# A change to a kernel

A Trainium2 kernel in raw Bass. Each change is traced through the code before it is run; then its result is given, and at the end why.

## The inputs

From the reference program:

~~~python
kernel_name = 'mk_recurrent_d1_jaxref_r8_95ae8a'
_drawn_inputs = setup_inputs
def setup_inputs(seed: int=0):
    np.random.seed(seed)
    _w = jnp.asarray
    def _L0_attn_setup():
        import jax, jax.numpy as jnp
        import numpy as np
        D_MODEL, N_HEADS, LATENT, ROPE = (512, 128, 64, 64)
        HEAD_DIM = D_MODEL // N_HEADS
        B, S = (2, 128)
        key = jax.random.key(seed)
        ks = jax.random.split(key, 9)
        def w(k, i, o):
            return jax.random.normal(k, (i, o), dtype=jnp.float32) * (1.0 / np.sqrt(i))
        return {'x': jax.random.normal(ks[0], (B, S, D_MODEL), dtype=jnp.float32), 'Wq_down': w(ks[1], D_MODEL, LATENT), 'Wq_up': w(ks[2], LATENT, N_HEADS * HEAD_DIM), 'Wq_rope': w(ks[3], D_MODEL, N_HEADS * ROPE), 'Wkv_down': w(ks[4], D_MODEL, LATENT), 'Wk_up': w(ks[5], LATENT, N_HEADS * HEAD_DIM), 'Wv_up': w(ks[6], LATENT, N_HEADS * HEAD_DIM), 'Wk_rope': w(ks[7], D_MODEL, ROPE), 'Wo': w(ks[8], N_HEADS * HEAD_DIM, D_MODEL)}
    _L0_attn_in = _L0_attn_setup()
    def _L0_ffn_setup():
        import jax, jax.numpy as jnp
        import numpy as np
        LORA_SCALING = 1.0 / 2.0
        def _qlora_linear(x, wq, A, B):
            w = jnp.tile(wq, (1, 4))
            base = x @ w.T
            lora = x @ A.T @ B.T
            return base + lora * LORA_SCALING
        key = jax.random.key(seed)
        ks = jax.random.split(key, 10)
        d, h, r = (512, 1376, 2)
        return {'x': jax.random.normal(ks[0], (16, 1, d), dtype=jnp.float32), 'w1q': jax.random.normal(ks[1], (h, d // 4), dtype=jnp.float32) * 0.02, 'a1': jax.random.normal(ks[2], (r, d), dtype=jnp.float32) * 0.02, 'b1': jax.random.normal(ks[3], (h, r), dtype=jnp.float32) * 0.02, 'w3q': jax.random.normal(ks[4], (h, d // 4), dtype=jnp.float32) * 0.02, 'a3': jax.random.normal(ks[5], (r, d), dtype=jnp.float32) * 0.02, 'b3': jax.random.normal(ks[6], (h, r), dtype=jnp.float32) * 0.02, 'w2q': jax.random.normal(ks[7], (d, h // 4), dtype=jnp.float32) * 0.02, 'a2': jax.random.normal(ks[8], (r, h), dtype=jnp.float32) * 0.02, 'b2': jax.random.normal(ks[9], (d, r), dtype=jnp.float32) * 0.02}
    _L0_ffn_in = _L0_ffn_setup()
    _d = {'L0_attn_x': _L0_attn_in['x'], 'L0_attn_Wq_down': _L0_attn_in['Wq_down'], 'L0_attn_Wq_up': _L0_attn_in['Wq_up'], 'L0_attn_Wq_rope': _L0_attn_in['Wq_rope'], 'L0_attn_Wkv_down': _L0_attn_in['Wkv_down'], 'L0_attn_Wk_up': _L0_attn_in['Wk_up'], 'L0_attn_Wv_up': _L0_attn_in['Wv_up'], 'L0_attn_Wk_rope': _L0_attn_in['Wk_rope'], 'L0_attn_Wo': _L0_attn_in['Wo'], 'L0_ffn_w1q': _L0_ffn_in['w1q'], 'L0_ffn_a1': _L0_ffn_in['a1'], 'L0_ffn_b1': _L0_ffn_in['b1'], 'L0_ffn_w3q': _L0_ffn_in['w3q'], 'L0_ffn_a3': _L0_ffn_in['a3'], 'L0_ffn_b3': _L0_ffn_in['b3'], 'L0_ffn_w2q': _L0_ffn_in['w2q'], 'L0_ffn_a2': _L0_ffn_in['a2'], 'L0_ffn_b2': _L0_ffn_in['b2']}
    _x0 = _d['L0_attn_x']
    _d['L0_attn_x'] = jax.random.normal(jax.random.fold_in(jax.random.key(seed), 1), (8, 256, 512), dtype=_x0.dtype)
    del _x0
    return _d
def setup_inputs(seed=0):
    import zlib
    import numpy as np
    out = dict(_drawn_inputs(seed))
    spreads = {}
    factors = {}
    for name, (base, spread) in spreads.items():
        noise = np.random.default_rng([zlib.crc32(name.encode()), seed]).standard_normal(out[name].shape)
        drawn = base * np.exp(spread * noise) if base else spread * noise
        out[name] = jnp.asarray(drawn.astype(out[name].dtype))
    for name, factor in factors.items():
        out[name] = (out[name] * factor).astype(out[name].dtype)
    return out
~~~

## The kernel

This version passes the check below. Parts that the changes do not touch are left out, as marked.

~~~python
import concourse.bass as bass
from concourse import mybir
# ... lines 3 to 8 stand in the diff
B, S, D = 8, 256, 512
T = B * S
H, HD, LAT, ROPE = 128, 4, 64, 64
KD = D // 128
GH, SH = 16, 4
G, NS = H // GH, GH // SH
PH = 2
G2 = H // (PH * NS)
NBP = B // 2
NT = G2 * NBP
SCALE = float(HD + ROPE) ** -0.5
FF = 1376
RANK = 2
FB = FF // 4
FR = [128, 128, FB - 256]
CH = 512
NC = T // CH
NE = 13
# ... lines 27 to 33 stand in the diff
        if offset:
            ctx.enter_context(nc.sbuf_tensor(f"below_{tensors[0][0]}", [128, offset // 4], F32))
        return [ctx.enter_context(nc.sbuf_tensor(name, shape, dt)) for name, shape, dt in tensors]
# ... lines 37 to 47 left out
        self.ct_lo, self.w_ready = ct_lo, w_ready
        self.proj_done = sem("proj_done")
        self.ct_in = [sem(f"ct_in{s}") for s in range(NS)]
        self.st_done = sem("st_done")
        self.av_done = sem("av_done")
        self.o_evac = sem("o_evac")
        self.o_stored = sem("o_stored")
# ... lines 55 to 57 left out
def hold(eng, passed, semaphore, value):
    eng.wait_ge(semaphore, value)
    eng.sem_inc(passed, 1)
def wait(eng, semaphore, value):
    if not (isinstance(value, int) and value <= 0):
        eng.wait_ge(semaphore, value)
def load_w(sp, w_stage, wq_rope, g, s, w_staged):
    sp.dma_start(w_stage[:, s % 2, :, :],
                 wq_rope[bass.ds(g // 2, 1), s].rearrange("o p (k a n) -> (o p) k a n", k=KD, a=2)
                 [:, :, bass.ds(g % 2, 1), :].rearrange("p k a n -> p k (a n)")).then_inc(w_staged[s % 2], 16)
def tiles_stored(eng, stored, tiles):
    for i in range(NST):
        uses = [u // NST + 1 for u in tiles if u % NST == i]
        if uses:
            eng.wait_ge(stored[i], 16 * max(uses))
def load_c(sp, c_dram, c_in, g, bp, c_loaded):
# ... lines 74 to 90 stand in the diff
    top = ExitStack()
    with top:
        def sb(ctx, name, shape, dt=F32):
            return ctx.enter_context(nc.sbuf_tensor(name, shape, dt))
        def sem(name):
            return top.enter_context(nc.semaphore(name))
        passed = sem("passed")
        stored = [sem(f"tile_stored{i}") for i in range(NST)]
        c_loaded = sem("c_loaded")
        ct_hi = sem("ct_hi")
        ct_lo = sem("ct_lo")
        ct_copy = sem("ct_copy")
        w_staged = [sem(f"w_staged{s}") for s in range(2)]
        w_hi = sem("w_hi")
        w_ready = sem("w_ready")
        pre = PreambleSemaphores(sem)
        at_sems = AttentionSemaphores(sem, ct_lo, w_ready)
        lora_raw, = region(nc, AT_KX, ("lora_raw", [64, T], F32))
        xs_sum, mk, own = region(nc, AT_P + 4 * NST * CH, ("xs_sum", [128, 2, CH // 128, 128], F32), ("mk", [128, 8], F32),
# ... lines 110 to 115 stand in the diff
            xl = sb(room, "xl", [128, KD, T], F32R)
            probs = sb(room, "probs", [128, NS, 2, 2, PH * S])
            w_stage = sb(room, "w_stage", [128, 2, KD, PH * ROPE])
            wh = sb(room, "wh", [128, NS, KD, PH * ROPE], F32R)
# ... lines 120 to 122 left out
            ident = sb(room, "ident", [128, 128])
            kc = sb(room, "kc", [128, T], F32R)
            krlh = sb(room, "krlh", [128, T], F32R)
            c_in = sb(room, "c_in", [128, CH])
            first = project_inputs(nc, sb, sem, passed, x_tok, wq_down, wkv_down, wk_rope, a1T, a3T, wv_up, wq_up, wk_up, v_dram, c_dram, s_dram,
# ... lines 128 to 134 stand in the diff
        block = top.enter_context(nc.Block())
# ... lines 136 to 165 left out
def project_inputs(nc, sb, sem, passed, x_tok, wq_down, wkv_down, wk_rope, a1T, a3T, wv_up, wq_up, wk_up, v_dram, c_dram, s_dram,
                   xh, xl, kc, krlh, c_in, ident, w_stage, wh, wl, wq_rope, w_staged, w_hi, w_ready, probs, stage,
                   stored, c_loaded, ct_hi, ct_lo, ct_copy, lora_raw, pre, mk, own, xn_even, xs_sum):
    NTL = CH // 128
    krh = kc[0:64, :]
    x_in = probs[:, :, :, :, :].rearrange("p a b c n -> p (a b c n)").rearrange("p (t d) -> p t d", d=D)
    ctx = ExitStack()
    with ctx:
# ... lines 174 to 180 left out
        cs = sb(ctx, "cs", [128, 2, CH], F32R)
# ... lines 182 to 480 left out
        def tensor(pe):
# ... lines 482 to 509 left out
            for c in range(NC):
# ... lines 511 to 515 left out
                wait(pe, pre.lora_raw_done, c)
# ... lines 517 to 521 left out
                for n in range(NE if c + 1 < NC else LATE[1][0]):
                    if n % 2 == 1 and n < 2 * NTL and c + 1 < NC:
                        transpose(c + 1, n // 2)
# ... lines 525 to 531 stand in the diff
    with ctx:
        slot1 = sb(ctx, "slot1", [128, NS, PH, 2, S], F32R)
        slot2 = sb(ctx, "slot2", [128, NS, PH, 2, S], F32R)
# ... lines 535 to 545 stand in the diff
        sx = ctx.enter_context(nc.psum_tensor("sx", [128, 2, 512], F32))
        pj = ctx.enter_context(nc.psum_tensor("pj", [128, 2 * S], F32))
        ob = ctx.enter_context(nc.psum_tensor("ob", [128, 2, S], F32))
        def bank(k):
            return ob[:, :, :].rearrange("p a n -> p (a n)") if k % 2 else pj[:, :]
# ... lines 551 to 556 stand in the diff
        s2_done = sem("s2_done")
        k_ready = at_sems.k_ready
        ct_in = at_sems.ct_in
# ... lines 560 to 563 left out
        mrow_ready = sem("mrow_ready")
# ... lines 565 to 570 stand in the diff
        o_evac = at_sems.o_evac
        o_stored = at_sems.o_stored
        class At:
            def __init__(self, g, first, last):
                self.g, self.first, self.last = g, first, last
            def live(self, k):
                return (k >= 0 or not self.first) and (k < STEPS or not self.last)
            def step(self, k):
# ... lines 579 to 584 stand in the diff
                body(at, k)
                head(eng, k)
            with eng.Fori(1, G2 - 1) as g:
# ... lines 588 to 594 left out
        def load_content(sp, at, k, heads=PH):
# ... lines 596 to 616 left out
        def sync(sp, head, tail):
# ... lines 618 to 622 left out
            def load_v(at, k):
# ... lines 624 to 628 left out
                sp.dma_start(v_it[:, bp % 2, :, :],
                             v_dram[bp * CH:(bp + 1) * CH, bass.ds(at.g * (PH * NS * HD), PH * NS * HD)]
                             .rearrange("(n p) d -> p n d", p=128)).then_inc(v_loaded, 16)
            def next_content(at, k):
# ... lines 633 to 635 left out
                load_c(sp, c_dram, c_in, at.g if bp else at.g + 1, bp, c_loaded)
            def store_o(at, k):
                bp = (k // NS) % NBP
                g = at.g if k >= 0 else at.g - 1
# ... lines 640 to 647 stand in the diff
            def body(at, k):
                if k % 2 and at.live(k - 3) and not (at.last and k > STEPS):
                    max_rows(at, k - 3)
                if at.live(k) and k < STEPS:
# ... lines 652 to 673 left out
        def gpsimd(pool, head, tail):
# ... lines 675 to 677 left out
            def body(at, k):
                s, u = k % NS, at.step(k)
                if at.live(k) and k < STEPS:
# ... lines 681 to 690 left out
                    if s == 2 and at.live(k + 2):
                        hold(pool, passed, k_ready, u + 1)
                        copies(k // NS + 1, at.turn(k) + 1)
# ... lines 694 to 713 stand in the diff
                for i in (1, 3):
                    nc.gpsimd.tensor_copy(c[:, i, :], c[:, 0, :]).then_inc(ct_copy, 1)
# ... lines 716 to 726 stand in the diff
                pads(s)
            pool.wait_ge(slot_zeroed, 2)
            pool.wait_ge(k1_filled, 2)
            pool.wait_ge(pre.krh_done, NC)
            groups(pool, body, head, tail)
        def scalar(act, head, tail):
            def content_hi(parity, t):
                act.wait_ge(c_loaded, 32 * (t + 1))
                nc.scalar.activation(content[parity % 2][:, 0, :], c_in[64:128, :], ACT.Copy).then_inc(ct_hi, 1)
            def body(at, k):
# ... lines 737 to 763 left out
                if at.live(k - 4) and k - 4 < STEPS:
                    exponentials(at, k - 4, 0)
                    if ending and k == STEPS + 1:
                        max_row(at, k - 3, sx[0:16, 0, 0:128])
                        p = (k - 3) // 2
                        act.wait_ge(mrow_ready, at.g * (STEPS // 2) + p + 1)
# ... lines 770 to 782 stand in the diff
                    refill(at.g, 3)
# ... lines 784 to 796 stand in the diff
            groups(act, body, head, tail)
        def vector(dve, head, tail):
            def content_lo(parity, t):
                c = content[parity % 2]
                dve.wait_ge(ct_hi, t + 1)
                nc.vector.tensor_tensor(c[:, 2, :], c_in[64:128, :], c[:, 0, :], ALU.subtract).then_inc(ct_lo, 1)
# ... lines 803 to 808 left out
            def body(at, k):
                if at.live(k - 2) and k - 2 < STEPS:
                    maxima(at, k - 2, 1)
                if at.live(k - 1) and k <= STEPS:
                    s = (k - 1) % NS
                    for e in range(PH):
                        dve.wait_ge(qh_done, 2 * at.step(k) + e - 1)
                        nc.vector.tensor_tensor(slot2[64:128, s, e, :, :],
                                                bank(k - 1)[64 * e:64 * e + 64, :].rearrange("p (a n) -> p a n", a=2),
# ... lines 818 to 824 stand in the diff
                        if at.last:
                            tail(dve, k, True)
# ... lines 827 to 832 stand in the diff
                s, v = k % NS, at.step(k)
# ... lines 834 to 853 stand in the diff
                if k % NS and k < 3 * NS and (k > NS or not at.first):
                    pe.wait_ge(o_evac, at.turn(k))
                if at.first and k == 0:
                    last = nc.tensor.transpose(row, mx[:, 0, :].bitcast(F32), ident[:, :])
                else:
                    if at.first and k == 2:
                        pe.wait_ge(unit_ready, 1)
                    last = nc.tensor.matmul(row, mx[:, (k // 2) % 2, :], unit[:, :], start=True, stop=True)
                last.then_inc(mt_done, 1)
# ... lines 863 to 868 stand in the diff
                        pe.wait_ge(pre.krh_copied, 16 * NC)
                    pe.wait_ge(mrow_in[s // 2], 16 * (at.turn(k) + 1))
                if at.live(k - 1):
                    pe.wait_ge(exp_done, 2 * v - 1 + kt)
# ... lines 873 to 928 left out
            def turn(at, k):
                for i in range(NS):
                    values(at, k + i, 0 if i else NS)
# ... lines 932 to 952 left out
def finish(nc, sb, at_sems, passed, sem, x_tok, xh, xl, lora, lora_raw, mk, ident, stored, s_dram, o_dram, r_dram, wo, w1qT, b1T, w3qT, b3T,
           w2qT, a2T, b2T, out_tok):
    NR = len(FR)
    NI = CH // 128
    MT = 11
# ... lines 958 to 960 left out
    x_raw_h, = region(nc, 0, ("x_raw_h", [128, KD, T], F32))
    a2, = region(nc, AT_A2, ("a2", [128, NR, 4, 32], F32))
    lora_hi, = region(nc, AT_CIN, ("lora_hi", [64, CH], F32R))
    den1 = [region(nc, at, (f"den1_{n}", [128, CH], F32))[0] for n, at in enumerate((AT_CIN, AT_KC + NR * CH * 4))]
    b13, b13_hi = region(nc, AT_W, ("b13", [128, 768], F32R), ("b13_hi", [128, 256], F32R))
    b13_raw, = region(nc, AT_W, ("b13_raw", [128, 768], F32))
    den, num = region(nc, AT_W + 4096, ("den", [128, KD, CH], F32), ("num", [128, KD, CH], F32))
    s_raw, sh = region(nc, AT_P, ("s_raw", [128, T], F32), ("sh", [128, T], F32R))
    sl, = region(nc, AT_P, ("sl", [128, T], F32R))
# ... lines 970 to 975 stand in the diff
# ... lines 976 to 987 left out
    with banks:
        up1, ap0, ap1, yp0, gp1, up0, gp0, zp = [
            banks.enter_context(nc.psum_tensor(name, [128, CH], F32))
# ... lines 991 to 1000 left out
    s_loaded = [sem(f"s_loaded{c}") for c in range(NC)]
    sh_done = sem("sh_done")
    sl_done = sem("sl_done")
# ... lines 1004 to 1020 left out
    den_loaded = sem("den_loaded")
    recip = sem("recip")
# ... lines 1023 to 1028 stand in the diff
    ol_done = sem("ol_done")
# ... lines 1030 to 1034 left out
    zh_done = sem("zh_done")
    z_done = sem("z_done")
# ... lines 1037 to 1045 left out
    def starting(c):
        return c == 0
    def ending(c):
        return c == NC - 1
# ... lines 1050 to 1057 stand in the diff
        for kt in range(KD):
            sp.dma_start(den[:, kt, :], r_dram[c % 2, 32 * kt:32 * kt + 32, :].unsqueeze(1).broadcast_to([32, HD, CH])
                         ).then_inc(den_spread, 16)
# ... lines 1061 to 1076 stand in the diff
            r = 32 * (2 * w + half)
# ... lines 1078 to 1082 left out
            for j in (0, 2) if half == 0 else (1,):
                lo = 3 * FB + 256 + 32 * j
                sp.dma_start(b13_rows[:, j // 2, 352:352 + PIECE[j]], src[:, lo:lo + PIECE[j]]
                             .unsqueeze(0).broadcast_to([LR // RANK, RANK, PIECE[j]])).then_inc(b_loaded, 16)
        if k in (5, 9):
# ... lines 1088 to 1093 left out
                         src[:, 3 * FB + 256:3 * FB + 320].rearrange("p (j f) -> p j f", j=2)).then_inc(w13_loaded[w], 16)
# ... lines 1095 to 1101 stand in the diff
            store_recip(sp, 0)
# ... lines 1103 to 1109 stand in the diff
                             a2T.rearrange("(j p) n -> p j n", j=4)[128 * r:128 * r + FR[r], :, :]).then_inc(a2_loaded, 16)
# ... lines 1111 to 1114 left out
        if k in (11, 13):
            sp.wait_ge(ab2_zero, 2)
            for j in range(2):
                row = 32 * (j + k - 11)
                sp.dma_start(b2_raw[row:row + 3 * RANK], blocks(b2T).unsqueeze(0).broadcast_to([3, RANK, 4, 128])).then_inc(b2_loaded, 16)
        if k == 16:
            sp.wait_ge(at_sems.proj_done, projected(15))
            load_num(sp, 0)
            for landed in at_sems.ct_in:
                sp.wait_ge(landed, 48 * NT)
            for row in (0, 32):
                sp.dma_start(lora[64 + row:64 + row + LR, :].bitcast(F32), lora[row:row + LR, :].bitcast(F32)).then_inc(lora_copied, 16)
# ... lines 1127 to 1139 stand in the diff
                sp.dma_start(xt[:, i % 2, :], x_tok[:, c * NI + i, :]).then_inc(xt_loaded[i % 2], 16)
            wait(sp, res_done, c * NI)
            load_xt(0)
            load_xt(1)
            if c + 1 < NC:
# ... lines 1145 to 1147 left out
                if c + 2 < NC:
# ... lines 1149 to 1154 stand in the diff
                        hs = slice(half * (CH // 2), (half + 1) * (CH // 2))
# ... lines 1156 to 1162 left out
                if i == 1 and c + 2 < NC:
                    sp.wait_ge(recip, c + 3)
# ... lines 1165 to 1171 stand in the diff
            sp.wait_ge(out_stored[i], 16 * (NC * NI // 2 + i))
    def pool_tail(pool, k):
        if k == 1:
            pool.wait_ge(at_sems.w_ready, NS * G2)
            nc.gpsimd.memset(b13_raw[:, :], 0.0).then_inc(b_zero, 1)
        if k in (4, 8):
# ... lines 1178 to 1184 stand in the diff
            pool.wait_ge(a2_loaded, 16 * NR)
# ... lines 1186 to 1197 stand in the diff
                if ending(c) and i == NI - 1:
                    break
# ... lines 1200 to 1214 stand in the diff
    def act_tail(act, k, waiting=False):
        if waiting:
            if k == 16:
                weight_o_hi(act, 1)
                act.wait_ge(w2_loaded, 16 * NR)
                for r in range(NR):
                    nc.scalar.activation(blocks(w2h[0:FR[r], r, :]), w2_raw[r][0:FR[r]], ACT.Copy).then_inc(w2_hi, 1)
                act.wait_ge(b2_loaded, 16 * 4)
# ... lines 1223 to 1228 stand in the diff
            wait(act, b_done, i)
            nc.scalar.activation(b13_hi[:, :], b13_raw[:, 256 * i:256 * i + 256], ACT.Copy, scale=0.5).then_inc(b_hi_done, 1)
        if k in (8, 12):
            w = k // 4 - 2
            act.wait_ge(w13_loaded[w], 48)
            for j in (0, 2):
                nc.scalar.activation(weight(xh, w)[:, j:j + 2, :], weight(x_raw, w)[:, j:j + 2, :],
                                     ACT.Copy).then_inc(w13_hi, 1)
# ... lines 1237 to 1278 left out
    def vector_head(dve, k, waiting=False):
        if waiting and k in (8, 12):
            for c in (0, 1) if k == 8 else (2, 3):
                cs = slice(c * CH, (c + 1) * CH)
                wait(dve, lora_done, c)
                nc.vector.tensor_copy(lora_hi[:, :], lora_raw[:, cs]).then_inc(lora_hi_done, 1)
# ... lines 1285 to 1292 stand in the diff
        nc.vector.tensor_tensor(wol[:, j:j + 2, :], wo_raw[:, j:j + 2, :], woh[:, j:j + 2, :],
# ... lines 1294 to 1299 stand in the diff
            if k == 16:
                weight_o_lo(dve, 0)
            return
        if k in (11, 14, 17):
            i = k // 3 - 3
            cs = slice(256 * i, 256 * i + 256)
            dve.wait_ge(b_hi_done, i + 1)
            nc.vector.tensor_scalar(b13_raw[:, cs], b13_raw[:, cs], mk[:, 2:3], None, ALU.mult).then_inc(b_masked, 1)
# ... lines 1308 to 1330 left out
    def vector_rest(dve):
# ... lines 1332 to 1362 left out
        def chunk(c):
# ... lines 1364 to 1388 left out
            wait(dve, z_done, c)
# ... lines 1390 to 1395 stand in the diff
                if ending(c) and i == NI - 1:
# ... lines 1397 to 1400 left out
                if i < 2:
                    wait(dve, out_stored[i % 2], 16 * (c * (NI // 2)))
# ... lines 1403 to 1414 left out
        cs = slice(c * CH, (c + 1) * CH)
# ... lines 1416 to 1432 left out
    def tensor_rest(pe):
# ... lines 1434 to 1532 left out
        for c in range(NC):
# ... lines 1534 to 1540 stand in the diff
def kernel(**inputs):
# ... lines 1542 to 1555 left out
        elif name in ("Wq_up", "Wk_up"):
# ... lines 1557 to 1569 left out
~~~

## The check

Each version is built for the chip and then run in the instruction-level simulator with its race detector on. The run must end, and the outputs must be finite and agree with the reference within bounds. A version can fail by a data race, a semaphore race, a deadlock, NaN or inf, wrong values, a read of memory that it has not written, or a refusal by the build. The simulator fills memory that was never written with NaN and refuses most reads of bytes that still belong to an earlier tile.

## Change 1, to the kernel above

~~~diff
--- before.py
+++ after.py
@@ -3,6 +3,8 @@
 from contextlib import ExitStack
 F32 = mybir.dt.float32
 F32R = mybir.dt.float32r
+F16 = mybir.dt.float16
+BF16 = mybir.dt.bfloat16
 ALU = mybir.AluOpType
 ACT = mybir.ActivationFunctionType
 AX = mybir.AxisListType
@@ -27,7 +29,11 @@
 NST = 6
 EPS = 1e-5
 LATE = {1: (8, 9), 2: (10, 11), 3: (12,)}
-AT_PROBS, AT_W, AT_P, AT_KC, AT_CIN, AT_SLOTS, AT_KX, AT_A2 = 65536, 98304, 118784, 136192, 152576, 154624, 195584, 211200
+AT_PROBS, AT_W, AT_P, AT_KC, AT_CIN, AT_SLOTS, AT_KX, AT_A2 = 65536, 98304, 118784, 136192, 152576, 154624, 195584, 210336
+SPLIT_FROM = 2 * NS
+ROWS = 32
+NV, NL = 2 * HD + 2, 6 * HD + 2
+SHIFT = 46.0
 def region(nc, offset, *tensors):
     ctx = ExitStack()
     with ctx:
@@ -74,17 +80,12 @@
     for a in range(2):
         sp.dma_start(c_in[64 + 32 * a:96 + 32 * a, :],
                      c_dram[a, bass.ds(32 * g, 32), bp * CH:(bp + 1) * CH]).then_inc(c_loaded, 16)
-def load_attention(sp, o_dram, dst, n, c, loaded):
-    for kt in range(KD):
-        sp.dma_start(dst[:, kt, :],
-                     o_dram[4 * kt:4 * kt + 4, :, bass.ds(c * CH, CH)]
-                     .rearrange("g (e r) n -> (g e) r n", e=PH)[:, 16 * n:16 * n + 16, :]).then_inc(loaded, 16)
 def attn_ffn_layer(nc, x, wq_down, wq_up, wq_rope, wkv_down, wk_up, wv_up, wk_rope, wo,
                    w1qT, a1T, b1T, w3qT, a3T, b3T, w2qT, a2T, b2T, out):
     v_dram = nc.dram_tensor("v_scratch", [T, H * HD], F32, kind="Internal").ap()
     c_dram = nc.dram_tensor("c_scratch", [2, H * HD, T], F32, kind="Internal").ap()
     s_dram = nc.dram_tensor("s_scratch", [128, T], F32, kind="Internal").ap()
-    o_dram = nc.dram_tensor("o_scratch", [G2, 64, T], F32, kind="Internal").ap()
+    o_dram = nc.dram_tensor("o_scratch", [G2, PH, 2, ROWS, T], F32, kind="Internal").ap()
     r_dram = nc.dram_tensor("r_scratch", [2, H, CH], F32, kind="Internal").ap()
     x_tok = x.rearrange("b s d -> (b s) d").rearrange("(n p) d -> p n d", p=128)
     out_tok = out.rearrange("b s d -> (b s) d").rearrange("(n p) d -> p n d", p=128)
@@ -110,6 +111,8 @@
                                  ("own", [128, 2], F32))
         xn_even, = region(nc, AT_KX + 4 * T, ("xn_even", [128, CH // 128, D], F32))
         unit, = region(nc, AT_KC - 512, ("unit", [128, 128], F32R))
+        pf, = region(nc, AT_P, ("pf", [128, 4, 2, PH * S], F32))
+        pw, = region(nc, AT_PROBS, ("pw", [128, NS, 2, 2, 2, PH * S], F16))
         room = ExitStack()
         with room:
             xh = sb(room, "xh", [128, KD, T], F32R)
@@ -128,7 +131,7 @@
                            xh, xl, kc, krlh, c_in, ident, w_stage, wh, wl, wq_rope, w_staged, w_hi, w_ready, probs, stage,
                            stored, c_loaded, ct_hi, ct_lo, ct_copy, lora_raw, pre, mk, own, xn_even, xs_sum)
             parts = attention(nc, sb, sem, at_sems, passed, xh, xl, kc, krlh, c_in, probs, w_stage, wh, wl, wq_rope,
-                              w_staged, w_hi, w_ready, ident, unit, v_dram, c_dram, o_dram, stored, c_loaded, ct_hi, ct_lo,
+                              w_staged, w_hi, w_ready, ident, unit, pf, pw, v_dram, c_dram, o_dram, stored, c_loaded, ct_hi, ct_lo,
                               ct_copy, pre, *first[5:])
         ends = finish(nc, sb, at_sems, passed, sem, x_tok, xh, xl, parts[5], lora_raw, mk, ident, stored, s_dram, o_dram, r_dram, wo, w1qT, b1T, w3qT,
                       b3T, w2qT, a2T, b2T, out_tok)
@@ -525,7 +528,7 @@
                     raise_up(pe, c, n)
         return sync, gpsimd, scalar, vector, tensor, store_tile, empty_tile, raise_up
 def attention(nc, sb, sem, at_sems, passed, xh, xl, kc, krlh, c_in, probs, w_stage, wh, wl, wq_rope, w_staged, w_hi,
-              w_ready, ident, unit, v_dram, c_dram, o_dram, stored, c_loaded, ct_hi, ct_lo, ct_copy, pre, store_tile, empty_tile, raise_up):
+              w_ready, ident, unit, pf, pw, v_dram, c_dram, o_dram, stored, c_loaded, ct_hi, ct_lo, ct_copy, pre, store_tile, empty_tile, raise_up):
     KC = 64 + 3 * HD * PH
     STEPS = NBP * NS
     ctx = ExitStack()
@@ -535,11 +538,13 @@
         k1 = sb(ctx, "k1", [128, NS, 2, S], F32R)
         kx = sb(ctx, "kx", [128, T], F32R)
         v_it = sb(ctx, "v_it", [128, 2, 4, PH * NS * HD])
-        vx = sb(ctx, "vx", [128, NS, 4, PH, 32])
+        va0 = sb(ctx, "va0", [128, NS, 2, PH, NL])
+        va1 = sb(ctx, "va1", [128, NS, 2, PH, NV])
         mx = sb(ctx, "mx", [128, 2, 16], F32R)
         mrow = sb(ctx, "mrow", [16, 2, 128], F32R)
-        o_sb = sb(ctx, "o_sb", [128, S])
+        o_sb = sb(ctx, "o_sb", [128, 2, S])
         warm = sb(ctx, "warm", [128, 8])
+        vb = sb(ctx, "vb", [128, NS, 4, PH, NL], BF16)
         content = [c[64:128, :].rearrange("p (i n) -> p i n", i=4) for c in (kc, kx)]
         krh = kc[0:64, :]
         st = ctx.enter_context(nc.psum_tensor("st", [128, 2, 2, PH * S], F32))
@@ -551,6 +556,7 @@
         slot_zeroed = sem("slot_zeroed")
         k1_filled = sem("k1_filled")
         vx_filled = sem("vx_filled")
+        FILLS = 3 * (NS + 1)
         proj_done = at_sems.proj_done
         qh_done = sem("qh_done")
         ql_done = at_sems.ql_done
@@ -565,6 +571,9 @@
         mrow_in = at_sems.mrow_in
         st_done = at_sems.st_done
         exp_done = sem("exp_done")
+        hi_done = sem("hi_done")
+        lo_done = [sem(f"lo_done{kt}") for kt in range(2)]
+        v_step = sem("v_step")
         v_loaded = sem("v_loaded")
         vx_ready = sem("vx_ready")
         av_done = at_sems.av_done
@@ -579,6 +588,10 @@
                 return self.g * STEPS + k
             def turn(self, k):
                 return self.g * NBP + k // NS
+            def split(self, k):
+                return k < 0 if self.last else k >= SPLIT_FROM or not self.first
+            def parts(self, k):
+                return self.step(k) - SPLIT_FROM + 1
         def groups(eng, body, head, tail):
             at = At(0, True, False)
             for k in range(STEPS):
@@ -640,8 +653,9 @@
                 hold(sp, passed, o_evac, at.turn(k) + 1)
                 for h in range(2):
                     b = 2 * bp + h
-                    sp.dma_start(o_dram[bass.ds(g, 1), :, b * S:(b + 1) * S].rearrange("a p n -> (a p) n"),
-                                 o_sb[64 * h:64 * h + 64, :]).then_inc(o_stored, 16)
+                    for q in range(2):
+                        sp.dma_start(o_dram[bass.ds(g, 1), :, q, :, b * S:(b + 1) * S].rearrange("a e p n -> (a e) p n"),
+                                     o_sb[64 * h:64 * h + 64, q, :]).then_inc(o_stored, 16)
             def stage_w(g, s, ready):
                 hold(sp, passed, w_ready, ready)
                 load_w(sp, w_stage, wq_rope, g, s, w_staged)
@@ -694,20 +708,53 @@
                         hold(pool, passed, ct_copy, 2 * at.turn(k) + 4)
                 if at.live(k - 4) and k - 4 < STEPS:
                     kk = k - 4
-                    if at.live(kk - NS):
-                        hold(pool, passed, av_done, u - 7)
-                    elif kk == 0:
-                        pool.wait_ge(vx_filled, NS + 1)
-                    if s == 0:
-                        hold(pool, passed, v_loaded, 16 * (at.turn(kk) + 1))
-                    nc.gpsimd.tensor_copy(
-                        vx[:, s, :, :, 4 * s:4 * s + 4],
-                        v_it[:, (kk // NS) % 2].rearrange("p n (e s r) -> p n e s r", e=PH, s=NS)[:, :, :, s, :]
-                    ).then_inc(vx_ready, 1)
+                    if at.split(kk):
+                        if s == 1:
+                            planes(at, kk - 1)
+                    else:
+                        whole(at, kk)
+                if at.live(k - 1) and k <= STEPS:
+                    hold(pool, passed, qh_done, 2 * u)
+                    nc.gpsimd.tensor_copy(slot2[0:64, (k - 1) % NS], slot1[0:64, (k - 1) % NS]).then_inc(s2_done, 1)
+                if at.live(k - 4) and at.split(k - 4):
+                    hold(pool, passed, hi_done, 2 * at.parts(k - 4) - 1)
+                    nc.gpsimd.tensor_tensor(pw[:, s, 0, 1], pf[:, 2 * (k % 2)], pw[:, s, 0, 0],
+                                            ALU.subtract).then_inc(lo_done[0], 1)
                 if k in (13, 14, 15) and not at.last:
                     refill(at.g + 1, k - 13)
                 if k == 0 and not at.first:
                     refill(at.g, 3)
+            def whole(at, k):
+                s, u = k % NS, at.step(k)
+                if at.live(k - NS):
+                    hold(pool, passed, av_done, u - 3)
+                elif k == 0:
+                    pool.wait_ge(vx_filled, FILLS)
+                if s == 0:
+                    hold(pool, passed, v_loaded, 16 * (at.turn(k) + 1))
+                v = [v_it[:, (k // NS) % 2].rearrange("p (h t) (e s r) -> p t h e s r", t=2, e=PH, s=NS)[:, t, :, :, s, :]
+                     for t in range(2)]
+                lo = HD * (s % 2)
+                nc.gpsimd.tensor_copy(va0[:, s, :, :, lo:lo + HD], v[0])
+                nc.gpsimd.tensor_copy(va1[:, s, :, :, lo:lo + HD], v[1]).then_inc(vx_ready, 1)
+            def planes(at, k):
+                first = 8 * (at.turn(k) - SPLIT_FROM // NS)
+                hold(pool, passed, v_loaded, 16 * (at.turn(k) + 1))
+                hold(pool, passed, av_done, at.step(k))
+                left = v_it[:, (k // NS) % 2].rearrange("p n (e a b r) -> p b a n e r", e=PH, a=2, b=2)
+                kept = vb[:, :, :, :, :].rearrange("p (a b) n e c -> p b a n e c", b=2)
+                for n, at_col in enumerate((0, NV, NV + 2 * HD)):
+                    for b in range(2):
+                        lo = at_col + HD * b
+                        ins = nc.gpsimd.tensor_copy(kept[:, b, :, :, :, lo:lo + HD], left[:, b])
+                        ins.then_inc(v_step if n < 2 else vx_ready, 1 if n < 2 else 2)
+                    if n < 2:
+                        hold(pool, passed, v_step, first + 4 * n + 2)
+                        for b in range(2):
+                            lo = at_col + HD * b
+                            nc.gpsimd.tensor_tensor(left[:, b], left[:, b], kept[:, b, :, :, :, lo:lo + HD],
+                                                    ALU.subtract).then_inc(v_step, 1)
+                        hold(pool, passed, v_step, first + 4 * n + 4)
             def copies(parity, t):
                 c = content[parity % 2]
                 hold(pool, passed, ct_hi, t + 1)
@@ -716,11 +763,15 @@
             def refill(g, s):
                 hold(pool, passed, w_hi, g * NS + s + 1)
                 nc.gpsimd.tensor_tensor(wl[:, s], w_stage[:, s % 2], wh[:, s], ALU.subtract).then_inc(w_ready, 1)
-            nc.gpsimd.memset(vx[:, :, :, :, :], 0.0).then_inc(vx_filled, 1)
-            pool.wait_ge(vx_filled, 1)
-            for s in range(NS):
-                nc.gpsimd.memset(vx[:, s, :, :, 16 + 4 * s:20 + 4 * s], 1.0).then_inc(vx_filled, 1)
-            pool.wait_ge(vx_filled, NS + 1)
+            stationary = (va0, va1, vb)
+            for t in stationary:
+                nc.gpsimd.memset(t[:, :, :, :, :], 0.0).then_inc(vx_filled, 1)
+            pool.wait_ge(vx_filled, 3)
+            for t in stationary:
+                for s in range(NS):
+                    one = 2 * HD + s % 2
+                    nc.gpsimd.memset(t[:, s, :, :, one:one + 1], 1.0).then_inc(vx_filled, 1)
+            pool.wait_ge(vx_filled, FILLS)
             pool.wait_ge(pre.kr_done, NC)
             pool.wait_ge(pre.xn_ready, T // 128)
             for s in range(2):
@@ -770,13 +821,15 @@
                         act.dma_start(slot1[KC:KC + 1, 2 * (p % 2):2 * (p % 2) + 2, :, :, :].bitcast(F32),
                                       mrow[:, p % 2, :].bitcast(F32)).then_inc(mrow_in[p % 2], 16)
                     exponentials(at, k - 4, 1)
+                    if at.split(k - 4):
+                        rounded(at, k - 4)
                 if s == (2 if at.first and k < NS else 0) and k < STEPS and at.live(k + NS):
                     content_hi(k // NS + 1, at.turn(k) + 1)
                 if s == 0 and at.live(k - 5):
                     act.wait_ge(av_done, at.step(k) - 4)
                     if at.live(k - 5 - NS):
-                        act.wait_ge(o_stored, 32 * at.turn(k - 5))
-                    nc.scalar.activation(o_sb[:, :], ob[:, 0, :], ACT.Copy).then_inc(o_evac, 1)
+                        act.wait_ge(o_stored, 64 * at.turn(k - 5))
+                    nc.scalar.activation(o_sb[:, :, :], ob[:, :, :], ACT.Copy).then_inc(o_evac, 1)
                 if k in (13, 14, 15) and not at.last:
                     refill(at.g + 1, k - 13)
                 if k == 0 and not at.first:
@@ -784,13 +837,27 @@
             def max_row(at, k, row):
                 p = k // 2
                 act.wait_ge(mt_done, at.g * (STEPS // 2) + p + 1)
-                nc.scalar.activation(mrow[:, p % 2, :], row, ACT.Copy).then_inc(mrow_ready, 1)
+                nc.scalar.activation(mrow[:, p % 2, :], row, ACT.Copy, bias=-SHIFT).then_inc(mrow_ready, 1)
             def exponentials(at, k, kt):
                 v = at.step(k)
-                if kt == 0 and at.live(k - NS):
-                    act.wait_ge(av_done, v - 3)
+                if at.split(k):
+                    dst = pf[:, 2 * (k % 2) + kt]
+                    if at.first and k == SPLIT_FROM:
+                        tiles_stored(act, stored, range(NC * NE))
+                    if not at.first or k >= SPLIT_FROM + 2:
+                        act.wait_ge(lo_done[kt], at.parts(k) - 2)
+                else:
+                    dst = probs[:, k % NS, kt]
+                    if kt == 0 and at.live(k - NS):
+                        act.wait_ge(av_done, v - 3)
                 act.wait_ge(st_done, 2 * v + kt + 1)
-                nc.scalar.activation(probs[:, k % NS, kt], st[:, kt], ACT.Exp, scale=SCALE).then_inc(exp_done, 1)
+                nc.scalar.activation(dst, st[:, kt], ACT.Exp, scale=SCALE).then_inc(exp_done, 1)
+            def rounded(at, k):
+                v = at.step(k)
+                act.wait_ge(av_done, v - 3)
+                for kt in range(2):
+                    act.wait_ge(exp_done, 2 * v + kt + 1)
+                    nc.scalar.activation(pw[:, k % NS, kt, 0], pf[:, 2 * (k % 2) + kt], ACT.Copy).then_inc(hi_done, 1)
             def refill(g, s):
                 act.wait_ge(w_staged[s % 2], 32 * g + 16 * (s // 2) + 16)
                 nc.scalar.activation(wh[:, s], w_stage[:, s % 2], ACT.Copy).then_inc(w_hi, 1)
@@ -818,7 +885,6 @@
                                                 slot1[0:64, s, e, :, :], ALU.subtract).then_inc(ql_done, 1)
                     if k % NS:
                         maxima(at, k - 1, 0)
-                    nc.vector.tensor_copy(slot2[0:64, s], slot1[0:64, s]).then_inc(s2_done, 1)
                     if k % NS == 0:
                         if at.first:
                             head(dve, k, True)
@@ -827,6 +893,10 @@
                         maxima(at, k - 1, 0)
                 if k % NS == (2 if at.first and k < NS else 0) and k < STEPS and at.live(k + NS):
                     content_lo(k // NS + 1, at.turn(k) + 1)
+                if at.live(k - 4) and at.split(k - 4):
+                    dve.wait_ge(hi_done, 2 * at.parts(k - 4))
+                    nc.vector.tensor_tensor(pw[:, k % NS, 1, 1], pf[:, 2 * (k % 2) + 1], pw[:, k % NS, 1, 0],
+                                            ALU.subtract).then_inc(lo_done[1], 1)
             groups(dve, body, head, tail)
         def tensor(pe, head, tail):
             def values(at, k, steps=1):
@@ -834,20 +904,28 @@
                 if steps:
                     pe.wait_ge(exp_done, 2 * (v + steps))
                     pe.wait_ge(vx_ready, v + steps)
+                    if at.split(k):
+                        for done in lo_done:
+                            pe.wait_ge(done, at.parts(k + steps - 1))
                 if at.first and k == 0:
-                    pe.wait_ge(vx_filled, NS + 1)
+                    pe.wait_ge(vx_filled, FILLS)
                 if at.last and k == 3 * NS:
                     pe.wait_ge(o_evac, at.turn(k))
                 elif s == 0:
                     pe.wait_ge(ql_done, 2 * v + 4 * NS)
                 for kt in range(2):
-                    for h in range(2):
-                        for e in range(PH):
-                            j = 32 * (PH * h + e)
-                            last = nc.tensor.matmul(ob[j:j + 32, 0, :], vx[:, s, 2 * h + kt, e, :],
-                                                    probs[:, s, kt, h, e * S:(e + 1) * S],
-                                                    start=(s == 0 and kt == 0), stop=(s == NS - 1 and kt == 1),
-                                                    tile_position=(0, j))
+                    for part in range(2) if at.split(k) else (None,):
+                        for h in range(2):
+                            for e in range(PH):
+                                j = 32 * (PH * h + e)
+                                if part is None:
+                                    v_part, p = (va0, va1)[kt][:, s, h, e, :], probs[:, s, kt, h, e * S:(e + 1) * S]
+                                else:
+                                    v_part, p = vb[:, s, 2 * h + kt, e, :], pw[:, s, kt, part, h, e * S:(e + 1) * S]
+                                m = NV if part is None and kt else NL
+                                last = nc.tensor.matmul(ob[j:j + m, s // 2, :], v_part, p,
+                                                        start=(s % 2 == 0 and kt == 0 and not part),
+                                                        stop=(s % 2 == 1 and kt == 1 and part != 0), tile_position=(0, j))
                 last.then_inc(av_done, 1)
             def transpose_maxima(at, k, row):
                 pe.wait_ge(red_done, 2 * at.step(k) + 4)
@@ -863,6 +941,8 @@
             def scores(at, k, kt):
                 s, v = k % NS, at.step(k)
                 b = 2 * ((k // NS) % NBP)
+                if kt == 0:
+                    pe.wait_ge(s2_done, v + 1)
                 if kt == 0 and k % 2 == 0:
                     if at.first and k == 0:
                         pe.wait_ge(pre.krl_done, NC)
@@ -970,6 +1050,7 @@
     hh, hl, zh = region(nc, AT_KC, ("hh", [128, NR, CH], F32R), ("hl", [128, NR, CH], F32R), ("zh", [128, CH], F32R))
     hid, hsum, gate, gt, res = region(nc, AT_SLOTS, ("hid", [128, NR, 4, CH], F32), ("hsum", [128, 2, CH], F32),
                                       ("gate", [128, 2, CH], F32), ("gt", [128, 2, CH], F32), ("res", [128, 2, CH], F32))
+    spare_tile, = region(nc, AT_CIN - 2048, ("spare_tile", [128, CH], F32))
     spare, = region(nc, AT_KX - 2048, ("spare", [128, 8], F32))
     oh, ol = region(nc, AT_PROBS, ("oh", [128, 2, KD, CH], F32R), ("ol", [128, 2, KD, CH], F32R))
     xt, z = region(nc, AT_KX + 4 * T, ("xt", [128, 2, CH], F32), ("z", [128, CH], F32R))
@@ -1023,6 +1104,8 @@
     r_stored = sem("r_stored")
     den_spread = sem("den_spread")
     num_loaded = sem("num_loaded")
+    num_done = sem("num_done")
+    part_loaded = [sem(f"part_loaded{i}") for i in range(4)]
     xt_loaded = [sem(f"xt_loaded{i}") for i in range(2)]
     on_done = sem("on_done")
     oh_done = sem("oh_done")
@@ -1050,8 +1133,8 @@
     def projected(k):
         return (G2 - 1) * NBP * NS + k + 1
     def load_den(sp, c):
-        sp.dma_start(den1[int(c == 1)][:, :], o_dram[:, :, c * CH:(c + 1) * CH].rearrange("g (e n s r) t -> (g e) n s r t", e=PH, n=2, r=HD)
-                     [:, 1, :, 0, :]).then_inc(den_loaded, 16)
+        sp.dma_start(den1[int(c == 1)][:, :], o_dram[:, :, :, 2 * HD:NV, c * CH:(c + 1) * CH]
+                     .rearrange("g e q i t -> (g e q) i t")).then_inc(den_loaded, 16)
     def store_recip(sp, c):
         sp.dma_start(r_dram[c % 2], den1[int(c == 1)][:, :]).then_inc(r_stored, 16)
     def spread_den(sp, c):
@@ -1061,16 +1144,31 @@
     def load_num(sp, c):
         for kt in range(KD):
             sp.dma_start(num[:, kt, :],
-                         o_dram[4 * kt:4 * kt + 4, :, c * CH:(c + 1) * CH]
-                         .rearrange("g (e r) n -> (g e) r n", e=PH)[:, 0:16, :]).then_inc(num_loaded, 16)
-    def sync_head(sp, k):
+                         o_dram[4 * kt:4 * kt + 4, :, :, 0:2 * HD, c * CH:(c + 1) * CH]
+                         .rearrange("g e q r n -> (g e q) r n")).then_inc(num_loaded, 16)
+    def num_part(c, n):
+        ring = [x_raw_h[:, 3, 3 * CH:], spare_tile[:, :]]
+        if c == 0:
+            ring += [gt[:, 0, :], gt[:, 1, :]]
+        return ring[n % len(ring)], len(ring)
+    def load_num_part(sp, c, n):
+        tile, tiles = num_part(c, n)
+        wait(sp, num_done, (c * 2 * KD + n - tiles + 1) if n >= tiles else 0)
+        kt, row = n % KD, NV + 2 * HD * (n // KD)
+        sp.dma_start(tile, o_dram[4 * kt:4 * kt + 4, :, :, row:row + 2 * HD, c * CH:(c + 1) * CH]
+                     .rearrange("g e q r n -> (g e q) r n")).then_inc(part_loaded[n % tiles], 16)
+    def parts_landed(c, n):
+        tiles = num_part(c, n)[1]
+        before = 0 if c == 0 else (2 if n % tiles < 4 else 0) + (c - 1) * KD
+        return part_loaded[n % tiles], 16 * (before + n // tiles + 1)
+    def sync_tail(sp, k):
         if k == 5:
             tiles_stored(sp, stored, range(NC * NE))
+            sp.wait_ge(at_sems.av_done, NS * (NT - NBP))
         if k in (5, 6, 8, 9):
             c = (5, 6, 8, 9).index(k)
             cs = slice(c * CH, (c + 1) * CH)
             sp.dma_start(s_raw[:, cs], s_dram[:, cs]).then_inc(s_loaded[c], 16)
-    def sync_tail(sp, k):
         if k in (2, 3, 6, 7):
             w, half = k % 2, k // 4
             src = (b1T, b3T)[w]
@@ -1095,7 +1193,7 @@
             sp.dma_start(raw[:, 2, 352:352 + PIECE[2]], src[:, 3 * FB + 320:4 * FB]).then_inc(w13_loaded[w], 16)
         if k == 11:
             sp.wait_ge(at_sems.ct_lo, NT)
-            sp.wait_ge(at_sems.o_stored, 32 * (NT - 3))
+            sp.wait_ge(at_sems.o_stored, 64 * (NT - 3))
             load_den(sp, 0)
         if k == 14:
             sp.wait_ge(recip, 1)
@@ -1103,7 +1201,7 @@
         if k == 13:
             sp.wait_ge(at_sems.proj_done, projected(11))
             sp.dma_start(wo_raw, wo.rearrange("(k p) n -> p k n", p=128)).then_inc(wo_loaded, 16)
-        if k == 3:
+        if k == 7:
             sp.wait_ge(ab2_zero, 1)
             for r in range(NR):
                 sp.dma_start(a2[0:FR[r], r, :, 0:RANK],
@@ -1127,13 +1225,17 @@
         if k == 17:
             sp.wait_ge(at_sems.mrow_in[1], 16 * NT)
             sp.wait_ge(at_sems.k_ready, NS * NT)
-            sp.wait_ge(at_sems.o_stored, 32 * (NT - 2))
+            sp.wait_ge(at_sems.o_stored, 64 * (NT - 2))
             load_den(sp, 1)
             sp.wait_ge(r_stored, 16)
             spread_den(sp, 0)
         if k == 18:
             sp.wait_ge(recip, 2)
             store_recip(sp, 1)
+        if k == 19:
+            sp.wait_ge(at_sems.st_done, 2 * NS * NT)
+            for n in range(2 * KD):
+                load_num_part(sp, 0, n)
     def sync_rest(sp):
         def chunk(c):
             def load_xt(i):
@@ -1149,6 +1251,8 @@
                     load_den(sp, c + 2)
                 sp.wait_ge(ol_done, (c + 1) * KD)
                 load_num(sp, c + 1)
+                for n in range(2 * KD):
+                    load_num_part(sp, c + 1, n)
             for i in range(NI):
                 if ending(c) and i == NI - 1:
                     for half in range(2):
@@ -1165,7 +1269,7 @@
                     sp.wait_ge(den_spread, (c + 1) * 16 * KD)
                     store_recip(sp, c + 2)
         sp.wait_ge(at_sems.av_done, NS * NT)
-        sp.wait_ge(at_sems.o_stored, 32 * NT)
+        sp.wait_ge(at_sems.o_stored, 64 * NT)
         for c in range(NC):
             chunk(c)
         for i in range(2):
@@ -1178,7 +1282,8 @@
             w = k // 4 - 1
             pool.wait_ge(at_sems.proj_done, projected(4 * w + 3))
             nc.gpsimd.memset(x_raw[:, :, w * CH + FB:w * CH + 384], 0.0).then_inc(pad_zero, 1)
-        if k == 2:
+        if k == 6:
+            pool.wait_ge(at_sems.av_done, NS * (NT - NBP))
             nc.gpsimd.memset(a2[:, :, :, :], 0.0).then_inc(ab2_zero, 1)
         if k == 9:
             nc.gpsimd.memset(b2_raw, 0.0).then_inc(ab2_zero, 1)
@@ -1186,12 +1291,22 @@
             for n in (1, 2):
                 nc.gpsimd.tensor_copy(a2[:, :, :, RANK * n:RANK * (n + 1)], a2[:, :, :, 0:RANK]).then_inc(a2_done, 1)
     def pool_rest(pool):
+        def summed(c):
+            pool.wait_ge(num_loaded, (c + 1) * 16 * KD)
+            for n in range(2 * KD):
+                if n >= KD:
+                    pool.wait_ge(num_done, c * 2 * KD + n - KD + 1)
+                pool.wait_ge(*parts_landed(c, n))
+                nc.gpsimd.tensor_tensor(num[:, n % KD, :], num[:, n % KD, :], num_part(c, n)[0],
+                                        ALU.add).then_inc(num_done, 1)
         def normalise(c, kt):
             if kt == 0:
-                pool.wait_ge(num_loaded, (c + 1) * 16 * KD)
                 pool.wait_ge(den_spread, (c + 1) * 16 * KD)
+            pool.wait_ge(num_done, (2 * c + 1) * KD + kt + 1)
             nc.gpsimd.tensor_tensor(num[:, kt, :], num[:, kt, :], den[:, kt, :], ALU.mult).then_inc(on_done, 1)
         def chunk(c):
+            if c + 1 < NC:
+                summed(c + 1)
             for i in range(NI):
                 if c + 1 < NC:
                     normalise(c + 1, i)
@@ -1200,15 +1315,11 @@
                 pool.wait_ge(xt_loaded[i % 2], 16 * (c * (NI // 2) + i // 2 + 1))
                 pool.wait_ge(prod_done, c * NI + i + 1)
                 nc.gpsimd.tensor_tensor(res[:, i % 2, :], res[:, i % 2, :], xt[:, i % 2, :], ALU.add).then_inc(res_done, 1)
+        summed(0)
         for kt in range(KD):
             normalise(0, kt)
         for c in range(NC):
             chunk(c)
-    def act_head(act, k):
-        if k in (6, 7, 10, 11):
-            c = (6, 7, 10, 11).index(k)
-            act.wait_ge(s_loaded[c], 16)
-            nc.scalar.activation(sh[:, c * CH:(c + 1) * CH], s_raw[:, c * CH:(c + 1) * CH], ACT.Copy).then_inc(sh_done, 1)
     def weight_o_hi(act, n):
         act.wait_ge(wo_loaded, 16)
         nc.scalar.activation(woh[:, 2 * n:2 * n + 2, :], wo_raw[:, 2 * n:2 * n + 2, :], ACT.Copy).then_inc(wo_hi, 1)
@@ -1223,6 +1334,10 @@
                 act.wait_ge(at_sems.k_ready, NS * NT)
                 nc.scalar.activation(hh[:, 0, :], b2_raw, ACT.Copy, scale=0.5).then_inc(b2_hi, 1)
             return
+        if k in (6, 7, 10, 11):
+            c = (6, 7, 10, 11).index(k)
+            act.wait_ge(s_loaded[c], 16)
+            nc.scalar.activation(sh[:, c * CH:(c + 1) * CH], s_raw[:, c * CH:(c + 1) * CH], ACT.Copy).then_inc(sh_done, 1)
         if k in (9, 13, 15):
             i = (9, 13, 15).index(k)
             act.wait_ge(b_loaded, 16 * 10)
@@ -1285,8 +1400,6 @@
                 dve.wait_ge(lora_hi_done, c + 1)
                 nc.vector.scalar_tensor_tensor(out=lora[0:64, cs], in0=lora_hi[:, :], scalar=mk[0:64, 0:1],
                                                in1=lora_raw[:, cs], op0=ALU.mult, op1=ALU.add).then_inc(lora_done, 1)
-                dve.wait_ge(sh_done, c + 1)
-                nc.vector.tensor_tensor(sl[:, cs], s_raw[:, cs], sh[:, cs], ALU.subtract).then_inc(sl_done, 1)
     def weight_o_lo(dve, n):
         j = 2 * n
         dve.wait_ge(wo_hi, n + 1)
@@ -1294,6 +1407,11 @@
                                 ALU.subtract).then_inc(wo_lo, 1)
     def vector_tail(dve, k, waiting=False):
         if waiting:
+            if k in (8, 12):
+                for c in (0, 1) if k == 8 else (2, 3):
+                    cs = slice(c * CH, (c + 1) * CH)
+                    dve.wait_ge(sh_done, c + 1)
+                    nc.vector.tensor_tensor(sl[:, cs], s_raw[:, cs], sh[:, cs], ALU.subtract).then_inc(sl_done, 1)
             if k == 12:
                 dve.wait_ge(den_loaded, 16)
                 nc.vector.reciprocal(den1[0][:, :], den1[0][:, :]).then_inc(recip, 1)
@@ -1390,6 +1508,8 @@
             nc.vector.tensor_copy(zh[:, :], zp[:, :]).then_inc(zh_done, 1)
             dve.wait_ge(zh_done, c + 1)
             wait(dve, y_done, c * NI)
+            if starting(c):
+                dve.wait_ge(at_sems.o_stored, 64 * NT)
             nc.vector.scalar_tensor_tensor(out=z[:, :], in0=zh[:, :], scalar=mk[:, 4:5], in1=zp[:, :],
                                            op0=ALU.mult, op1=ALU.add).then_inc(z_done, 1)
             for i in range(NI):
@@ -1534,7 +1654,7 @@
             chunk(c)
     def nothing(eng, k):
         pass
-    return ((sync_head, sync_tail, sync_rest), (nothing, pool_tail, pool_rest), (act_head, act_tail, act_rest),
+    return ((nothing, sync_tail, sync_rest), (nothing, pool_tail, pool_rest), (nothing, act_tail, act_rest),
             (vector_head, vector_tail, vector_rest), (nothing, tensor_tail, tensor_rest))
 _INS = ["x", "Wq_down", "Wq_up", "Wq_rope", "Wkv_down", "Wk_up", "Wv_up", "Wk_rope", "Wo"]
 _FFN = ["w1q", "a1", "b1", "w3q", "a3", "b3", "w2q", "a2", "b2"]
~~~

### Trace

1. Hunks in order.
 - Constants: F16, BF16, `AT_A2` = 210336, `SPLIT_FROM` = 8, `ROWS` = 32, `NV` = 10, `NL` = 26, `SHIFT`.
 - `load_attention` goes; `o_dram` becomes [G2, 2, 2, 32, T].
 - `pf` lies at AT_P and `pw` (F16) at AT_PROBS; `vx` gives way to `va0`, `va1`, `vb`; `o_sb` doubles.
 - New semaphores `hi_done`, `lo_done`, `v_step`; new `split`, `parts`.
 - Four stores per turn; Pool gets `whole`, `planes`, the slot2 copy and one low part. ACT gets `rounded` and a bias on `mrow`; DVE gets the other low part.
 - PE multiplies both parts into both halves of `ob` and waits for `s2_done`.
 - finish: `spare_tile`, `num_part` ring, `summed`, s loads moved to the last group, a2 moved to k 6/7, an added DVE wait before `z`.

2. Space. From AT_SLOTS 154624: slot1 and slot2 end at 187392, k1 at 195584, kx at 203776, v_it at 204800. va0 (1664) ends at 206464, va1 (640) at 207104, mx at 207232, mrow at 208256, o_sb at 210304, warm at 210336, vb (1664) at 212000. Usable space is about 212992, so it fits. `AT_A2` = 210336 is vb's start; a2 takes 1536 bytes, to 211872.

3. Aliases. `pf` is 4·2·512·4 = 16384 bytes, 118784 to 135168. The stage tiles end at 131072, xs_sum at 135168, and mk begins there, so mk survives. `pw` is 32·512·2 = 32768 bytes, as `probs`, and each step slot is 8192 bytes in both. Stage tiles against pf: `tiles_stored(act, stored, range(NC * NE))` precedes the first pf write at k = 8.
 vb overlaps xn_even's last tile, which vx did not reach. The preamble waits that order Pool behind those reads are left out; nothing printed shows a race.

4. Does the accumulation survive two groups in one bank? Step s = 0 starts on half 0, s = 1 adds to it, s = 2 starts on half 1. The Trainium skill's PSUM page says a start clears bits, not data, over the bank and quadrant. Half 0 is complete by then: `turn` runs s in order on PE. In a split step `not part` is true only for part 0, and part 1 adds. In an unsplit step kt 0 writes 26 rows and kt 1 adds 10; rows 10 to 25 receive zeros from va0's memset. Holds.

5. ACT now reads all 128 rows of both halves, but matmuls write only 26 of each 32 rows. Are rows 26 to 31 NaN? `bank(k)` for odd k is `ob`, and DVE reads its 64-row halves over both column halves, so projections filled all 128 rows first. Finite.

6. Step arithmetic. `split` parses as `(k < 0) if last else (k >= 8 or not first)`. First group: steps 8 to 15; middle: all; last: only negative ones. `parts(8)` = 1. Pool at body 12 waits hi_done 1, DVE hi_done 2. A middle step g = 1, k = 0: parts 9, hi waits 17 and 18. Last k = -1: 240 - 1 - 8 + 1 = 232, matching 232 split steps. pf slots repeat every two steps and `lo_done[kt] >= parts - 2` covers the reuse. It also implies the rounding read was done, since the low part waited for it.

7. `planes`: turn 2 gives first = 0; copies bring v_step to 2, subtracts to 4, then 6 and 8; turn 3 starts at 8. The two last copies add 2 each to `vx_ready`, so 4 per turn, as PE expects. vb has one buffer; `hold(..., av_done, at.step(k))` waits for all earlier values. Columns 0, 10, 18, plus 4b, reach 26; ones at 8 and 9 stay.
 Access patterns: `left[:, b]` has free strides a 8, n 32, e 16, r 1; n and e join (32 = 2·16), and in vb 52 = 2·26 does too. Three free dims, which fits a 3-D form if the builder merges them; the copies and subtracts depend on that.

8. Could Pool block itself? At body 4m+1 `planes` needs the turn ending at step 4m-5. That turn needs Pool's lo part of body 4m-1, DVE's of the same body, planes of body 4m-3 and ql of step 4m-1 (DVE body 4m). None follows Pool body 4m+1. ACT's `rounded` waits `v - 3`, the bound exponentials had. No cycle in the printed lines.

9. The moved slot2 copy: `qh_done >= 2*u` covers both heads of step k-1. PE now waits `s2_done >= v + 1`. slot1's rewrite follows scores of the old step, which follow the copy. The removed DVE increment leaves Pool as the sole incrementer.

10. Probs from split to whole in the last group: kt 0 waits `av_done, v - 3`, so pw readers are done. `whole` increments only after the va1 copy; Pool's cores each take instructions in order, and completion joins all eight, so va0 has landed too.

11. Mixed matmul: vb is BF16 and pw F16. Both are 2-byte operands; the Trainium skill does not say a mix is refused. Numerically SCALE·46 is about 5.6, so a peak is either near 264 or near 0.004. Neither overflows fp16, and high plus low keeps enough digits; three bf16 pieces hold v.

12. DRAM layout. Row j = 64h + 32e + r is stored as (e, r) at q. The destination has three dims against two in SBUF; `load_den` already paired such shapes. den takes rows 8:10 as (g e q i), 128 rows, head s = 2q + i. num takes 8 rows per (g e q), 128 per kt. Parts take rows 10:18 and 18:26. `o_stored` is 64 per turn, and every printed bound is scaled.

13. Ring. c = 0 has 4 tiles, two uses each, counts 16 and 32. c = 1 has 2 tiles: before = 2, counts 48 to 96; c = 2 before = 6. Loads with n >= tiles wait num_done; c >= 1, n < 2 has none. That closes through `ol_done >= (c+1)*KD`, which needs normalise, which needs all sums of c. At k = 19 n = 4..7 wait num_done 1..4; `summed(0)` gives these once num (k = 16) and tiles 0..3 landed. Pool needs nothing later from SP.
 Tile bytes: spare_tile 150528 to 152576 begins where zh ends and aliases krlh; gt aliases k1; both follow `st_done, 2*NS*NT`. Who else uses x_raw_h[:, 3, 1536:] is left out.

14. Tail moves. s loads at k = 5 and the a2 memset at k = 6 wait av_done 240, past every split value, so pf and vb are free. sh at ACT 6, 7, 10, 11 precedes sl at DVE 8 and 12. z (207872 to 209920) overlaps o_sb; `dve.wait_ge(at_sems.o_stored, 64 * NT)` closes it.

15. No fault was found. The riskiest new access is the reuse of pf and pw across three engines, closed by `act.wait_ge(lo_done[kt], at.parts(k) - 2)` and `av_done, v - 3`. Left over are builder treatment of the BF16/F16 pair and of the four-dim patterns, and the unseen preamble waits. The forecast is a pass.

Verdict before the run: it passes the check (chance of passing: 76 in 100).

### Result

The version passed the check. It also gave the right result on a Trainium2 chip.

## Why change 1 passed

A near version failed with a data race:

~~~text
RaceCondition: Single-core race (core 0)
WRITE(z) without proper synchronization with prior op READ(o_sb) that updates o_stored to 4048, but this WRITE only waited on o_stored >= 4032. The prior op is SDMA packets on HWDGE queue of SP (qSPDynamicHW) engines 0,1 (#1529 on engine 0).
Prior Instruction I-1088 :  SP DMACopy out=[dt.float32@o_scratch_set+3933696:[[131072, 2], [2048, 32], [1, 256]]] in=[dt.float32@o_sb_set:[[512, 64], [1, 1], [1, 256]]] queue=qSPDynamicHW mode=Copy oob_is_err=True cce_op=AluOpType.bypass single_packet=False ant_dge_precooked=False  update:S[o_stored]+=16
[cut]
~~~

From that version to this one:

~~~diff
--- before.py
+++ after.py
@@ -1509,4 +1509,6 @@
             dve.wait_ge(zh_done, c + 1)
             wait(dve, y_done, c * NI)
+            if starting(c):
+                dve.wait_ge(at_sems.o_stored, 64 * NT)
             nc.vector.scalar_tensor_tensor(out=z[:, :], in0=zh[:, :], scalar=mk[:, 4:5], in1=zp[:, :],
                                            op0=ALU.mult, op1=ALU.add).then_inc(z_done, 1)
~~~

The tight place is `z` over `o_sb`. `z` starts at 203776 + 4096 = 207872 and ends at 209920. The doubled `o_sb` now lies at 208256 to 210304, so they share 1664 bytes. In the old layout `vx` took 4096 bytes and `o_sb` began at 210048, past the end of `z`, so no such wait was needed.

The attention group now makes four stores per turn, so 64 turns bring `o_stored` to 64·64 = 4096. ACT's last evacuation waits `64 * at.turn(k - 5)` with turn 63, which is 4032. That is the value the near version's message says the write of `z` had waited for. Likely it reached DVE through ACT. The read it names raises `o_stored` to 4048: the first of the last turn's four stores, which reads `o_sb`. SP waits for `64 * NT`, but nothing carried that to DVE before its first write of `z`.

Here DVE has `if starting(c): dve.wait_ge(at_sems.o_stored, 64 * NT)` directly before that write. 4096 is the sum of every store, so all of them have finished reading. Later chunks follow on the same engine. The deciding rule is in the message and in the Trainium skill's DMA page: only the full increment shows that a transfer is complete.

The trace in hindsight. Step 14 decided it: it found `z` (207872 to 209920) over `o_sb` and quoted the wait that closes it, the one the near version lacks. Step 15 ranked the reuse of `pf` and `pw` as riskiest; its two quoted waits do stand in the code. Steps 3 and 13 rested on left-out lines (the preamble waits behind `xn_even`, the other users of `x_raw_h`). Steps 7 and 11 left the builder's treatment of the four-dim patterns and the BF16/F16 pair open; the passing build and the correct chip result settle both for this kernel.

To carry over. When a buffer grows inside a region that later tensors alias by fixed offsets, recompute every overlap in bytes, and check that the engine making the first new write waits, itself or through another engine's waits and increments, for the full count of the old buffer's last DMA reads, not the count known one turn earlier.
